# A change to a kernel

A Trainium2 kernel in Tile for eight cores. Each change is traced through the code before it is run; then its result is given, and at the end why.

## The inputs

From the reference program:

~~~python
kernel_name = 'mk_conv_attn_hybrid_d2_conv_nchw128_f0d9c6'
~~~

The reference program's inputs, by name, type and shape, before any split over the cores:

~~~text
x: bfloat16 [4, 128, 64, 64]
L0_conv_Wq: bfloat16 [64, 128]
L0_conv_sq: bfloat16 [64]
L0_conv_bq: bfloat16 [64]
L0_conv_Wk: bfloat16 [64, 128]
L0_conv_sk: bfloat16 [64]
L0_conv_bk: bfloat16 [64]
L0_conv_Wvg: bfloat16 [256, 128]
L0_conv_svg: bfloat16 [256]
L0_conv_bvg: bfloat16 [256]
L0_conv_Wp: bfloat16 [128, 128]
L0_conv_sp: bfloat16 [128]
L0_conv_bp: bfloat16 [128]
L1_attn_W: bfloat16 [128, 128]
L1_attn_b: bfloat16 [128]
L1_ffn_W: bfloat16 [128, 128]
L1_ffn_V: bfloat16 [128, 128]
L1_ffn_gamma: bfloat16 [128]
L1_ffn_beta: bfloat16 [128]
~~~

## The kernel

This version passes the check below. Parts that the changes do not touch are left out, as marked.

~~~python
import contextlib
import ml_dtypes
import numpy as np
import concourse.bass as bass
import concourse.tile as tile
from concourse import mybir
from concourse.libnrt import (
    PhysicalAddress,
    get_dma_mask_from_physical,
    logical_to_physical_core_id,
)
F32 = mybir.dt.float32
BF = mybir.dt.bfloat16
AF = mybir.ActivationFunctionType
ALU = mybir.AluOpType
GROUPS = [list(range(8))]
P = 128
NARMS = 512
SHIFT_B = 64.0
WARM = 6
LCH = 4
SUM_LO = 1e-30
SUM_HI = 1e30
VV_MAX = 1.25
def input_shard_spec():
    return {}
def _target(arm, rank, limit=16):
    lg = arm.logical - arm.logical % 8 + rank
    phys = logical_to_physical_core_id(lg, arm.node_id_4, trn_type="TRN2")
    mask = get_dma_mask_from_physical(arm.pa.phys, phys)
    engines = [e for e in range(16) if mask >> e & 1][:limit]
    assert len(engines) == limit
    pa = PhysicalAddress.from_phys(phys, node_id=arm.node_id_4)
    return pa.pnc, pa.rid, sum(1 << e for e in engines)
def fallback(tc, x, out, *, wqT, wkT, wvgT, wpT, w1, w2, vT, rowt, qk4, ones_bf, mhalf, consts, ident_bf, identg, gam, bet):
    nc = tc.nc
    v, a, pe, gp = nc.vector, nc.scalar, nc.tensor, nc.gpsimd
    X = mybir.AxisListType.X
    ident = consts[:, 0:128]
    with contextlib.ExitStack() as st:
# ... lines 41 to 44 left out
        t2T = big.tile([P, 4, 4096], F32, name="f_t2T")
        x2T = big.tile([P, 4, 4096], BF, name="f_x2T")
        bst = big.tile([P, 128, 6], F32, name="f_bst")
        w2T = big.tile([P, P], BF, name="f_w2T")
        def psum(dt=F32):
            return pss.tile([P, 512 if dt == F32 else 1024], dt, name="fs", tag="fs")
        def rsqrt(dst, var, eps):
            v.tensor_scalar(out=dst, in0=var, scalar1=eps, scalar2=None, op0=ALU.add)
            gp.tensor_tensor(out=dst, in0=dst, in1=mhalf[:, 0:1], op=ALU.pow)
        def layer_norm(src, dst):
            s6 = wk_.tile([P, 6], F32, name="fs6")
            mv = wk_.tile([P, 2], F32, name="fmv")
            rs = wk_.tile([P, 1], F32, name="frs")
            v.bn_stats(out=s6[:], in_=src)
            v.bn_aggr(out=mv[:], in_=s6[:])
            rsqrt(rs[:], mv[:, 1:2], 1e-5)
            v.tensor_scalar(out=dst, in0=src, scalar1=mv[:, 0:1], scalar2=rs[:], op0=ALU.subtract, op1=ALU.mult)
        def transposed(src, dst):
            t = psum(BF)
            pe.transpose(out=t[:, 0:128], in_=src, identity=ident_bf[:])
            v.tensor_copy(out=dst, in_=t[:, 0:128])
        def attend(q, keys, vals):
            m8 = wk_.tile([P, 8], F32, name="fm8")
# ... lines 68 to 71 left out
            nm = wk_.tile([P, 1], F32, name="fnm")
            v.tensor_reduce(out=nm[:], in_=m8[:], axis=X, op=ALU.max)
            v.tensor_scalar(out=nm[:], in0=nm[:], scalar1=-1.0, scalar2=None, op0=ALU.mult)
            o = pso.tile([P, 512], F32, name="fo", tag="fo")
            for c in range(8):
                s = psum()
                pe.matmul(s[:], lhsT=q, rhs=keys[:, c * 512 : (c + 1) * 512], start=True, stop=True)
                p = wk_.tile([P, 512], BF, name="fp")
# ... lines 80 to 83 left out
                pT = wk_.tile([P, 512], BF, name="fpT")
# ... lines 85 to 90 left out
            oc = wk_.tile([P, 129], F32, name="foc")
            v.tensor_copy(out=oc[:], in_=o[:, 0:129])
            r = wk_.tile([P, 1], F32, name="fr")
# ... lines 94 to 96 left out
        with tc.sbuf_pool(name="fbat", bufs=1) as bat:
            xk = bat.tile([P, 4096], BF, name="f_x")
            xn = bat.tile([P, 4096], BF, name="f_xn")
            q2T = xn
            qf = bat.tile([P, 4096], BF, name="f_q")
            kf = bat.tile([P, 4096], BF, name="f_k")
            va = bat.tile([P, 32, 132], BF, name="f_v")
            ga = bat.tile([P, 32, P], BF, name="f_g")
            t1 = bat.tile([P, 32, P], F32, name="f_t1")
            xl = bat.tile([P, 32, 132], BF, name="f_xl")
            gst = bat.tile([P, 8, 6], F32, name="f_gst")
            gm = bat.tile([P, 8], F32, name="f_gm")
            v.memset(va[:], 1.0)
            v.memset(xl[:], 1.0)
            with tc.For_i(0, 4, 1) as b:
# ... lines 112 to 133 left out
                for t in range(32):
# ... lines 135 to 138 left out
                    tmp = wk_.tile([P, P], BF, name="ftmp")
                    a.activation(tmp[:], s[:, 128:256], AF.Tanh, scale=0.5)
                    v.tensor_scalar(out=ga[:, t, :], in0=tmp[:], scalar1=0.25, scalar2=0.25, op0=ALU.mult, op1=ALU.add)
                with tc.For_i(0, 32, 1) as qt:
                    oc, r = attend(qf[0:64, bass.ds(qt * 128, 128)], kf[0:64, :], va)
                    tm = wk_.tile([P, P], BF, name="ftm")
                    v.tensor_scalar(out=tm[:], in0=oc[:, 0:128], scalar1=r[:, 0:1], scalar2=1.0, op0=ALU.mult, op1=ALU.add)
                    v.tensor_tensor(out=tm[:], in0=tm[:], in1=ga[:, bass.ds(qt, 1), :].rearrange("p t c -> p (t c)"), op=ALU.mult)
                    gT = wk_.tile([P, P], BF, name="fgT")
# ... lines 148 to 152 left out
                    tt = wk_.tile([P, P], F32, name="ftt")
                    v.tensor_copy(out=tt[:], in_=y[:, 0:128])
                    v.tensor_copy(out=t1[:, bass.ds(qt, 1), :].rearrange("p t c -> p (t c)"), in_=tt[:])
                    xx = wk_.tile([P, P], BF, name="fxx")
                    layer_norm(tt[:], xx[:])
                    v.tensor_copy(out=xl[:, bass.ds(qt, 1), 0:128].rearrange("p t c -> p (t c)"), in_=xx[:])
                    xT = wk_.tile([P, P], BF, name="fxT")
# ... lines 160 to 163 left out
                with tc.For_i(0, 32, 1) as qt:
                    oc, r = attend(q2T[:, bass.ds(qt * 128, 128)], q2T, xl)
                    t2 = wk_.tile([P, P], F32, name="ft2")
# ... lines 167 to 170 left out
                    xx = wk_.tile([P, P], BF, name="fxx2")
                    layer_norm(t2[:], xx[:])
                    xT = wk_.tile([P, P], BF, name="fxT2")
# ... lines 174 to 182 left out
        with tc.sbuf_pool(name="fscan", bufs=1) as sc:
            ys = sc.tile([P, 4097, 4], BF, name="f_ys")
            bn = sc.tile([P, 6], F32, name="f_bn")
            dg = sc.tile([P, P], BF, name="f_dg")
            w2aT = sc.tile([P, P], BF, name="f_w2aT")
# ... lines 188 to 196 left out
            with tc.For_i(0, 4096, 64) as t0:
                wx = wk_.tile([P, 4, 64], BF, name="fwx")
                v.tensor_copy(out=wx[:], in_=x2T[:, :, bass.ds(t0, 64)])
                y = wk_.tile([P, 65, 4], BF, name="fy")
# ... lines 201 to 207 left out
            for b in range(4):
                for c in range(0, 4096, 1024):
                    ob = wk_.tile([P, 1024], BF, name="fob")
                    v.tensor_tensor(out=ob[:], in0=t2T[:, b, c : c + 1024], in1=ys[:, 1 + c : 1025 + c, b], op=ALU.add)
                    nc.sync.dma_start(out=out[b, :, :, :].rearrange("c h w -> c (h w)")[:, c : c + 1024], in_=ob[:])
def kernel(tc, ins, outs):
# ... lines 214 to 218 left out
    gp = nc.gpsimd
# ... lines 220 to 227 left out
    seldram = nc.inline_tensor(np.tile(sel_np.reshape(1, 72), (P, 1)), name="sel_tab")
    outer = contextlib.ExitStack()
    ctx = contextlib.ExitStack()
    with outer, ctx:
        keep = outer.enter_context(tc.sbuf_pool(name="keep", bufs=1))
        cst = ctx.enter_context(tc.sbuf_pool(name="cst", bufs=1))
        wrk = ctx.enter_context(tc.sbuf_pool(name="wrk", bufs=3))
# ... lines 235 to 237 left out
        ps_o = ctx.enter_context(tc.psum_pool(name="ps_o", bufs=1))
        pid = nc.partition_id()
        batch = pid // 2
        half = pid % 2
        xk = cst.tile([P, 4096], BF, name="xk")
        consts = keep.tile([P, 384], F32, name="consts")
        mhalf0 = cst.tile([P, 1], F32, name="mhalf0")
# ... lines 245 to 252 left out
        def load(name, src, shape, eng):
            t = (keep if name in ("w1", "w2", "gam", "bet") else cst).tile(shape, BF, name="in_" + name)
            eng.dma_start(out=t[:], in_=src)
            return t
        col = lambda ap: ap.rearrange("(p one) -> p one", one=1)
        row = lambda ap: ap.rearrange("(one p) -> one p", one=1)
        warm = cst.tile([P, 1], F32, name="warm")
        a.activation(warm[:], mhalf0[:], AF.Exp)
        ident_bf = keep.tile([P, P], BF, name="ident_bf")
        rowt = keep.tile([1, 1024], BF, name="rowt")
        def load_row(name, c0, eng):
            n = ins[name].shape[0]
            eng.dma_start(out=rowt[0:1, c0 : c0 + n], in_=row(ins[name]))
# ... lines 266 to 276 left out
        wp = load("wp", ins["L0_conv_Wp"][:, :], [P, P], nc.sync)
# ... lines 278 to 282 left out
        selt = cst.tile([P, 9], F32, name="selt")
        nc.sync.dma_start(out=selt[:], in_=seldram[:, bass.ds(pid * 9, 9)])
        odd = selt[:, 8:9]
        VS = 132
        KVW = 512 + 4 * VS
        ones_bf = keep.tile([P, P], BF, name="ones_bf")
        ones32 = cst.tile([P, P], F32, name="ones32")
        gp.memset(ones32[:], 1.0)
        mhalf = keep.tile([P, 4], F32, name="mhalf")
        wkT = keep.tile([P, 2, P], BF, name="wkT")
        va = cst.tile([P, 32, VS], BF, name="va")
        kv_own = [cst.tile([P, KVW], BF, name=f"kvown{g}") for g in range(4)]
        kv_oth = [cst.tile([P, KVW], BF, name=f"kvoth{g}") for g in range(4)]
        bshift = cst.tile([P, 1], F32, name="bshift")
        v.memset(mhalf[:], -0.5)
        v.memset(ones_bf[:], 1.0)
        v.memset(wkT[:], 0.0)
        gp.memset(va[:, :, 128:129], 1.0)
        gp.memset(bshift[:], -SHIFT_B)
        for g in range(4):
            gp.memset(kv_own[g][:, 512:].rearrange("p (t c) -> p t c", c=VS)[:, :, 128:VS], 1.0)
        def psum(name, dt=F32):
            return ps_s.tile([P, 1024 if dt == F32 else 2048], dt, name=name, tag="s")
        gst = cst.tile([P, 5, 6], F32, name="gst")
        gacc = cst.tile([P, 4], F32, name="gacc")
        junk = cst.tile([P, 1024], BF, name="junk")
        for i, cs in enumerate((slice(2048, 3072), slice(3584, 4096))):
            n = cs.stop - cs.start
            a.activation(junk[:, 0:n], xk[:, cs], AF.Copy, accum_out=gacc[:, 2 * i : 2 * i + 1])
            a.activation(junk[:, 0:n], xk[:, cs], AF.Square, accum_out=gacc[:, 2 * i + 1 : 2 * i + 2])
        for i, c in enumerate((0, 1, 2, 3, 6)):
            v.bn_stats(out=gst[:, i, :], in_=xk[:, c * 512 : (c + 1) * 512])
        gmv = cst.tile([P, 2], F32, name="gmv")
        v.bn_aggr(out=gmv[:], in_=gst[:].rearrange("p a b -> p (a b)"))
        v.scalar_tensor_tensor(out=gmv[:, 1:2], in0=gmv[:, 0:1], scalar=gmv[:, 0:1], in1=gmv[:, 1:2], op0=ALU.mult, op1=ALU.add)
        pg = psum("pg")
        pe.matmul(pg[:, 0:2], lhsT=consts[:, 256:384], rhs=gacc[:, 0:2], start=True, stop=False)
        pe.matmul(pg[:, 0:2], lhsT=consts[:, 128:256], rhs=gmv[:], start=False, stop=False)
        pe.matmul(pg[:, 0:2], lhsT=consts[:, 256:384], rhs=gacc[:, 2:4], start=False, stop=True)
        gm = cst.tile([P, 4], F32, name="gm")
        v.tensor_copy(out=gm[:, 0:2], in_=pg[:, 0:2])
        v.scalar_tensor_tensor(out=gm[:, 2:3], in0=gm[:, 0:1], scalar=gm[:, 0:1], in1=gm[:, 1:2], op0=ALU.mult, op1=ALU.subtract)
        v.tensor_scalar(out=gm[:, 2:3], in0=gm[:, 2:3], scalar1=-1.0, scalar2=1e-5, op0=ALU.mult, op1=ALU.add)
        gp.tensor_tensor(out=gm[:, 3:4], in0=gm[:, 2:3], in1=mhalf[:, 0:1], op=ALU.pow)
        xn = [cst.tile([P, 512], BF, name=f"xn{i}") for i in range(8)]
        def xnorm(i, eng=v):
            eng.tensor_scalar(
                out=xn[i][:], in0=xk[:, i * 512 : (i + 1) * 512],
                scalar1=gm[:, 0:1], scalar2=gm[:, 3:4], op0=ALU.subtract, op1=ALU.mult,
            )
        def xn_tile(t):
            return xn[t // 4][:, (t % 4) * 128 : (t % 4 + 1) * 128]
        qk4 = keep.tile([P, 4], F32, name="qk4")
        bbc = cst.tile([P, 768], F32, name="bbc")
        wqT = keep.tile([P, P], BF, name="wqT")
        wvgT = keep.tile([P, 256], BF, name="wvgT")
        wpT = keep.tile([P, P], BF, name="wpT")
        w2p = keep.tile([P, P], BF, name="w2p")
        w2T = cst.tile([P, P], BF, name="w2T")
        vT = keep.tile([P, P], BF, name="vT")
        pw = psum("pw", BF)
        pe.transpose(out=pw[:, 0:64], in_=wq[:], identity=ident_bf[0:64, 0:64])
        pe.transpose(out=pw[:, 64:128], in_=wk[:], identity=ident_bf[0:64, 0:64])
        for j in range(2):
            pe.transpose(out=pw[:, 128 * (j + 1) : 128 * (j + 2)], in_=wvg[:, j, :], identity=ident_bf[:])
        v.tensor_copy(out=wqT[:].rearrange("p (z c) -> p z c", z=2), in_=pw[:, 0:64].unsqueeze(1).to_broadcast([P, 2, 64]))
        v.tensor_copy(out=wkT[:].rearrange("p a (z c) -> p (a z) c", z=2)[:, 0:4:3, :], in_=pw[:, 64:128].unsqueeze(1).to_broadcast([P, 2, 64]))
        pb = psum("pb")
        for k in range(2):
            c1 = min(1024, 256 + 512 * (k + 1))
            pe.matmul(pb[:, 512 * k : 512 * k + c1 - 256 - 512 * k], lhsT=ones_bf[0:1, :], rhs=rowt[0:1, 256 + 512 * k : c1], start=True, stop=True)
        v.tensor_copy(out=bbc[:], in_=pb[:, 0:768])
        pc = psum("pc")
        for k in range(4):
            for r in (0, 64):
                pe.matmul(pc[r : r + 64, k : k + 1], lhsT=rowt[0:1, 64 * k : 64 * k + 64], rhs=ones_bf[0:1, 0:1], start=True, stop=True, skip_group_check=True)
        v.tensor_copy(out=qk4[:], in_=pc[:, 0:4])
        v.tensor_scalar(out=qk4[:, 0:3:2], in0=qk4[:, 0:3:2], scalar1=0.125, scalar2=None, op0=ALU.mult)
        v.tensor_tensor(out=wvgT[:], in0=pw[:, 128:384], in1=bbc[:, 256:512], op=ALU.mult)
        qd = [cst.tile([P, 512], BF, name=f"qd{g}") for g in range(4)]
        kp = [cst.tile([P, 512], BF, name=f"kp{i}") for i in range(4)]
        ga = cst.tile([P, 16, P], BF, name="ga")
        def qproj(g):
            t = psum(f"pq{g}")
            pe.matmul(t[:, 0:512], lhsT=wqT[:], rhs=xn[g][:], start=True, stop=True)
            v.tensor_scalar(out=qd[g][:], in0=t[:, 0:512], scalar1=qk4[:, 2:3], scalar2=qk4[:, 0:1], op0=ALU.mult, op1=ALU.add)
        def kproj(i):
            t = psum(f"pk{i}")
            pe.matmul(t[:, 0:512], lhsT=wkT[:, 0, :], rhs=xn[i][:], start=True, stop=False)
            pe.matmul(t[:, 0:512], lhsT=wkT[:, 1, :], rhs=xn[4 + i][:], start=False, stop=True)
            if i == 0:
                a.activation(kp[i][:], t[:, 0:512], AF.Identity, bias=qk4[:, 1:2], scale=qk4[:, 3:4])
            else:
                v.tensor_scalar(out=kp[i][:], in0=t[:, 0:512], scalar1=qk4[:, 3:4], scalar2=qk4[:, 1:2], op0=ALU.mult, op1=ALU.add)
        def proj8(name, tiles, w0, pe_bias=False):
            t = psum(name)
            if pe_bias:
                for k in range(2):
                    pe.matmul(
                        t[:, 512 * k : 512 * k + 512].rearrange("p (t c) -> p t c", c=128), lhsT=ones_bf[0:1, :],
                        rhs=rowt[0:1, 256 + w0 : 256 + w0 + 128].unsqueeze(1).to_broadcast([1, 4, 128]), start=True, stop=False, skip_group_check=True,
                    )
            for n, tt in enumerate(tiles):
                pe.matmul(t[:, n * 128 : (n + 1) * 128], lhsT=xn_tile(tt), rhs=wvgT[:, w0 : w0 + 128], start=(n % 4 == 0 and not pe_bias), stop=True, skip_group_check=True)
            if pe_bias:
                return t[:].rearrange("p (t c) -> p t c", c=128)
            h = wr2.tile([P, 8, P], F32, name="hvg")
            v.tensor_tensor(
                out=h[:], in0=t[:].rearrange("p (t c) -> p t c", c=128),
                in1=bbc[:, w0 : w0 + 128].unsqueeze(1).to_broadcast([P, 8, 128]), op=ALU.add,
            )
            return h[:]
        va4 = va[:].rearrange("p (z t) c -> p z t c", z=2)
        def vproj(i):
            h = proj8(f"pv{i}", [4 * i + n for n in range(4)] + [16 + 4 * i + n for n in range(4)], 0, i == 0)
            a.activation(va4[:, :, 4 * i : 4 * i + 4, 0:128], h.rearrange("p (z t) c -> p z t c", z=2), AF.Tanh, scale=0.5)
        def gproj(i):
            h = proj8(f"pg{i}", [8 * i + n for n in range(8)], 128)
            tmp = wr2.tile([P, 8, P], BF, name="gtmp")
            a.activation(tmp[:], h, AF.Tanh, scale=0.5)
            v.tensor_scalar(out=ga[:, 8 * i : 8 * i + 8, :], in0=tmp[:], scalar1=0.25, scalar2=0.25, op0=ALU.mult, op1=ALU.add)
        def late_weights():
            v.tensor_scalar(out=w2p[:], in0=w2[:], scalar1=w2[:, 127:128], scalar2=None, op0=ALU.subtract)
            t = psum("pw3", BF)
            pe.transpose(out=t[:, 0:128], in_=wp[:], identity=ident_bf[:])
            pe.transpose(out=t[:, 128:256], in_=w2p[:], identity=ident_bf[:])
            pe.transpose(out=t[:, 256:384], in_=vv[:], identity=ident_bf[:])
            v.tensor_tensor(out=wpT[:], in0=t[:, 0:128], in1=bbc[:, 640:768], op=ALU.mult)
            v.tensor_copy(out=w2T[:], in_=t[:, 128:256])
            v.tensor_copy(out=vT[:], in_=t[:, 256:384])
            t = psum("pvv")
            pe.matmul(t[:, 0:128], lhsT=vv[:], rhs=vv[:], start=True, stop=True)
            v.tensor_reduce(out=vflag[:], in_=t[:, 0:128], axis=mybir.AxisListType.X, op=ALU.add, apply_absolute_value=True)
            v.tensor_scalar(out=vflag[:], in0=vflag[:], scalar1=VV_MAX, scalar2=None, op0=ALU.is_gt)
            v.tensor_scalar(out=identg[:], in0=ident, scalar1=gam[:, 0:1], scalar2=None, op0=ALU.mult)
        bcol = cst.tile([P, P], BF, name="bcol")
        gp.memset(bcol[:], 0.0)
        identg = keep.tile([P, P], F32, name="identg")
        sums = cst.tile([P, 32], F32, name="sums")
        vflag = cst.tile([P, 1], F32, name="vflag")
        flag_mine = cst.tile([P, 2], F32, name="flag_mine")
        flag_all = cst.tile([P, 8, 2], F32, name="flag_all")
        SW = 9 + WARM // 2
        stat_mine = cst.tile([P, SW], F32, name="stat_mine")
        gp.memset(stat_mine[:], 0.0)
        stat_all = cst.tile([P, 8, SW], F32, name="stat_all")
        outg = [cst.tile([P, 8, 512], BF, name=f"outg{g}") for g in range(4)]
        t1 = cst.tile([P, 16, P], F32, name="t1")
        t2T = cst.tile([P, 2048], F32, name="t2T")
        x2T = cst.tile([P, 8 + 2048], BF, name="x2T")
        gp.memset(x2T[:], 1.0)
        bst = cst.tile([P, 6, 6], F32, name="bst")
        shared = [t[:] for t in kv_oth] + [stat_all[:], flag_all[:]] + [t[:] for t in outg]
        cc = ctx.enter_context(tc.collective(replica_groups=GROUPS, shared_outs=shared, sems=10))
        def rsqrt_ln(src4, st, mv, rs, eps):
            n = len(src4)
            for s in range(n):
                v.bn_stats(out=st[:, s, :], in_=src4[s])
            for s in range(n):
                v.bn_aggr(out=mv[:, s, :], in_=st[:, s, :])
            v.tensor_scalar(out=rs[:, 0:n], in0=mv[:, 0:n, 1], scalar1=eps, scalar2=None, op0=ALU.add)
            gp.tensor_tensor(out=rs[:, 0:n], in0=rs[:, 0:n], in1=mhalf[:, 0:n], op=ALU.pow)
        def layer_norm(src4, eps, dst4):
            st = wrk.tile([P, 4, 6], F32, name="lnst")
            mv = wrk.tile([P, 4, 2], F32, name="lnmv")
            rs = wrk.tile([P, 4], F32, name="lnrs")
            rsqrt_ln(src4, st, mv, rs, eps)
            for s in range(len(src4)):
                v.tensor_scalar(out=dst4[s], in0=src4[s], scalar1=mv[:, s, 0:1], scalar2=rs[:, s : s + 1], op0=ALU.subtract, op1=ALU.mult)
        def epi_a(g, o):
            oc = wrk.tile([P, 4, VS], F32, name="oc")
            for h in range(2):
                v.tensor_copy(out=oc[:, 2 * h : 2 * h + 2, 0:129], in_=o[h][:, 0 : 2 * VS].rearrange("p (t c) -> p t c", c=VS)[:, :, 0:129])
            gp.tensor_copy(out=sums[:, 4 * g : 4 * g + 4], in_=oc[:, :, 128])
            rs = wrk.tile([P, 4], F32, name="rsa")
            gt = wrk.tile([P, 4, P], BF, name="gated")
            tm = wrk.tile([P, 4, P], BF, name="tma")
            v.reciprocal(out=rs[:], in_=oc[:, :, 128])
            for s in range(4):
                v.tensor_scalar(out=tm[:, s, :], in0=oc[:, s, 0:128], scalar1=rs[:, s : s + 1], scalar2=1.0, op0=ALU.mult, op1=ALU.add)
            v.tensor_tensor(out=gt[:], in0=tm[:], in1=ga[:, g * 4 : g * 4 + 4, :], op=ALU.mult)
            yield
            yield
            tp = psum(f"tpa{g}", BF)
            for s in range(4):
                pe.transpose(out=tp[:, s * 128 : (s + 1) * 128], in_=gt[:, s, :], identity=ident_bf[:])
            gT = wrk.tile([P, 512], BF, name="gT")
            v.tensor_copy(out=gT[:], in_=tp[:, 0:512])
            yield
            y = psum(f"ya{g}")
            for s in range(4):
                tt = g * 4 + s
                os_ = y[:, s * 128 : (s + 1) * 128]
                pe.matmul(os_, lhsT=xk[:, tt * 128 : (tt + 1) * 128], rhs=ident_bf[:], start=(s == 0), stop=False, skip_group_check=True)
                pe.matmul(os_, lhsT=gT[:, s * 128 : (s + 1) * 128], rhs=wpT[:], start=False, stop=True, skip_group_check=True)
            v.tensor_tensor(
                out=t1[:, g * 4 : g * 4 + 4, :], in0=y[:, 0:512].rearrange("p (t c) -> p t c", c=128),
                in1=bbc[:, 512:640].unsqueeze(1).to_broadcast([P, 4, 128]), op=ALU.add,
            )
            kv = kv_own[g]
            vv_ = kv[:, 512:].rearrange("p (t c) -> p t c", c=VS)
            layer_norm([t1[:, g * 4 + s, :] for s in range(4)], 1e-5, [vv_[:, s, 0:128] for s in range(4)])
            yield
            yield
            yield
            tp = psum(f"tpb{g}", BF)
            for s in range(4):
                pe.transpose(out=tp[:, s * 128 : (s + 1) * 128], in_=vv_[:, s, 0:128], identity=ident_bf[:])
            xT = wrk.tile([P, 512], BF, name="xT")
            v.tensor_copy(out=xT[:], in_=tp[:, 0:512])
# ... lines 493 to 496 left out
            for arm in tc.SwitchCoreId([mybir.EngineType.Pool], n=NARMS):
                pnc, rid, mask = _target(arm, (arm.logical % 8) ^ 1)
                cc.remote_dma(kv_oth[g][:], kv[:], remote_sem=cc.sems[g], pid=pnc, routing_id=rid, dma_engine_mask=mask)
            cc.wait_inc(cc.sems[g], 16, acquire=[kv_oth[g][:]])
            yield
        def epi_b(g, o, subs, slot):
            n = len(subs)
            s0 = g * 4 + subs[0]
            c0 = s0 * 128
            oc = wrk.tile([P, 4, VS], F32, name="oc")
            for h in range(len(o)):
                m = n // len(o)
                v.tensor_copy(out=oc[:, m * h : m * h + m, 0:129], in_=o[h][:, 0 : m * VS].rearrange("p (t c) -> p t c", c=VS)[:, :, 0:129])
            gp.tensor_copy(out=sums[:, 16 + s0 : 16 + s0 + n], in_=oc[:, 0:n, 128])
            rs = wrk.tile([P, 4], F32, name="rsb")
            t2 = wrk.tile([P, 4, P], F32, name="t2")
            v.reciprocal(out=rs[:, 0:n], in_=oc[:, 0:n, 128])
            for s in range(n):
                v.scalar_tensor_tensor(out=t2[:, s, :], in0=oc[:, s, 0:128], scalar=rs[:, s : s + 1], in1=t1[:, s0 + s, :], op0=ALU.mult, op1=ALU.add)
            x2 = wrk.tile([P, 4, P], BF, name="x2")
            layer_norm([t2[:, s, :] for s in range(n)], 1e-5, [x2[:, s, :] for s in range(n)])
            yield
            yield
            tp = psum(f"tpc{s0}", BF)
            for s in range(n):
                pe.transpose(out=tp[:, s * 128 : (s + 1) * 128], in_=x2[:, s, :], identity=ident_bf[:])
            v.tensor_copy(out=x2T[0:127, WARM + c0 : WARM + c0 + n * 128], in_=tp[0:127, 0 : n * 128])
            yield
            wx = psum(f"wx{s0}")
            pe.matmul(wx[:, 0 : n * 128], lhsT=w2T[:], rhs=x2T[:, WARM + c0 : WARM + c0 + n * 128], start=True, stop=True)
            v.bn_stats(out=bst[:, slot, :] if slot < 6 else stat_mine[:, 3:9], in_=wx[:, 0 : n * 128])
            yield
            tq = psum(f"tpd{s0}")
            for s in range(n):
                pe.transpose(out=tq[:, s * 128 : (s + 1) * 128], in_=t2[:, s, :], identity=ident)
            v.tensor_copy(out=t2T[:, c0 : c0 + n * 128], in_=tq[:, 0 : n * 128])
            yield
        pend = []
        def advance(n=1):
            for _ in range(n):
                for it in list(pend):
                    try:
                        next(it)
                    except StopIteration:
                        pend.remove(it)
        def front_a(g, j):
            s = psum(f"sa{g}_{j}")
            for k in range(2):
                r = slice(64 * k, 64 * k + 64)
                pe.matmul(s[:, k * 512 : (k + 1) * 512], lhsT=kp[j // 4][r, (j % 4) * 128 : (j % 4 + 1) * 128], rhs=qd[g][r, :], start=True, stop=True)
            p = ptp.tile([P, 1024], BF, name="pa", tag="p")
            a.activation(p[:], s[:], AF.Exp)
            return p
        def kv_tile(i):
            src = (kv_own, kv_oth)[i // 4 % 2][i // 8]
            s = i % 4
            return src[:, s * 128 : (s + 1) * 128], src[:, 512 + s * VS : 512 + s * VS + 129]
        def front_b(g, j):
            s = psum(f"sb{g}_{j}")
            for k in range(2):
                pe.matmul(s[:, k * 512 : (k + 1) * 512], lhsT=kv_tile(2 * j + k)[0], rhs=kv_own[g][:, 0:512], start=True, stop=True)
            p = ptp.tile([P, 1024], BF, name="pb", tag="p")
            a.activation(p[:], s[:], AF.Exp, bias=bshift[:, 0:1])
            return p
        def new_o(nm):
            return [ps_o.tile([P, 512], F32, name=f"o{h}{nm}", tag=f"o{h}") for h in range(2)]
        def av(o, p, vt, first, last):
            for s in range(4):
                pe.matmul(
                    o[s // 2][:, (s % 2) * VS : (s % 2) * VS + 129], lhsT=p[:, s * 128 : (s + 1) * 128], rhs=vt,
                    start=(first and s % 2 == 0), stop=last, skip_group_check=True,
                )
        probs = {}
        xnorm(0, v)
        xnorm(4, v)
        qproj(0)
        kproj(0)
        with tc.manual_schedule(engines={mybir.EngineType.PE}):
            probs["a", 0, 0] = front_a(0, 0)
            probs["a", 0, 1] = front_a(0, 1)
            vproj(0)
            for i in (1, 5, 2, 6, 3, 7):
                xnorm(i)
            hooks = {
                (0, 0): [lambda: kproj(1), lambda: vproj(1)],
                (0, 1): [lambda: kproj(2), lambda: vproj(2)],
                (0, 2): [lambda: kproj(3), lambda: vproj(3)],
                (0, 4): [lambda: qproj(1), lambda: gproj(0)],
                (0, 5): [late_weights],
                (0, 6): [lambda: gproj(1)],
                (1, 3): [lambda: qproj(2)],
                (2, 3): [lambda: qproj(3)],
            }
            for g in range(4):
                o = new_o(f"a{g}")
                for b in range(8):
                    for j in (2 * b + 2, 2 * b + 3):
                        gg, jj = g + j // 16, j % 16
# ... lines 595 to 605 left out
        LEAD = 17
        fronts = [(g, j) for g in range(4) for j in range(16)]
        nf = 0
        def run_fronts(upto):
            nonlocal nf
            while nf < min(upto, len(fronts)):
                probs[("b",) + fronts[nf]] = front_b(*fronts[nf])
                nf += 1
        run_fronts(2)
        for g in range(3):
            o = new_o(f"b{g}")
            for j in range(16):
# ... lines 618 to 621 left out
                for k in range(2):
                    av(o, p[:, k * 512 : (k + 1) * 512], kv_tile(2 * j + k)[1], j == 0 and k == 0, j == 15 and k == 1)
                advance(2 if g == 0 else (j % 2))
            pend.append(epi_b(g, o, [0, 1, 2, 3], g))
        run_fronts(64)
        for s in range(4):
            o = ps_o.tile([P, 512], F32, name=f"ol{s}", tag=f"o{s % 2}")
# ... lines 629 to 631 left out
                    o[:, 0:129], lhsT=p[:, (i % 2) * 512 + s * 128 : (i % 2) * 512 + (s + 1) * 128], rhs=kv_tile(i)[1],
                    start=(i == 0), stop=(i == 31),
                )
                if i % 8 == 7:
                    advance()
            pend.append(epi_b(3, [o], [s], 3 + s))
        while pend:
            advance()
        bmv = cst.tile([P, 2], F32, name="bmv")
        v.bn_aggr(out=bmv[:], in_=bst[:].rearrange("p a b -> p (a b)"))
        v.memset(stat_mine[:, 0:1], 1920.0)
        v.tensor_copy(out=stat_mine[:, 1:2], in_=bmv[:, 0:1])
        v.tensor_scalar(out=stat_mine[:, 2:3], in0=bmv[:, 1:2], scalar1=1920.0, scalar2=None, op0=ALU.mult)
        v.tensor_copy(out=stat_mine[0:127, 9:SW].bitcast(BF), in_=x2T[0:127, 2048 : 2048 + WARM])
        cc.remote_dma_broadcast_einops(stat_all[:], stat_mine[:], remote_sem=cc.sems[4], repeat="R p f -> S p R f")
        cc.wait_inc(cc.sems[4], 16, acquire=[stat_all[:]])
        bsum = cst.tile([P, 8], F32, name="bsum")
        w2aT = cst.tile([P, P], BF, name="w2aT")
        dg = cst.tile([P, P], BF, name="dg")
        v.bn_aggr(out=bsum[:, 0:2], in_=stat_all[:, :, 0:9])
        v.tensor_scalar(out=bsum[:, 2:3], in0=bsum[:, 1:2], scalar1=1e-5, scalar2=None, op0=ALU.add)
        gp.tensor_tensor(out=bsum[:, 3:4], in0=bsum[:, 2:3], in1=mhalf[:, 0:1], op=ALU.pow)
        v.tensor_scalar(out=dg[:], in0=identg[:], scalar1=bsum[:, 3:4], scalar2=None, op0=ALU.mult)
        pwa = psum("pwa")
        pe.matmul(pwa[:, 0:128], lhsT=w2p[:], rhs=dg[:], start=True, stop=False)
        v.tensor_scalar(out=bsum[:, 4:5], in0=gam[:], scalar1=bsum[:, 3:4], scalar2=-1.0, op0=ALU.mult, op1=ALU.mult)
        v.scalar_tensor_tensor(out=bcol[:, 127:128], in0=bsum[:, 0:1], scalar=bsum[:, 4:5], in1=bet[:], op0=ALU.mult, op1=ALU.add)
        pe.matmul(pwa[:, 0:128], lhsT=bcol[:], rhs=ident_bf[:], start=False, stop=True)
        v.tensor_copy(out=w2aT[:], in_=pwa[:, 0:128])
        hx = cst.tile([P, WARM, 8], F32, name="hx")
        v.tensor_tensor(
            out=hx[:], in0=stat_all[:, :, 9:SW].bitcast(BF).rearrange("p r f -> p f r"),
            in1=selt[:, 0:8].unsqueeze(1).to_broadcast([P, WARM, 8]), op=ALU.mult,
        )
        with nc.allow_low_precision("one summand is nonzero"):
            v.tensor_reduce(out=x2T[0:127, 0:WARM], in_=hx[0:127, :, :], axis=mybir.AxisListType.X, op=ALU.add)
        fl = cst.tile([P, 32], F32, name="fl")
        v.tensor_scalar(out=fl[:], in0=sums[:], scalar1=SUM_LO, scalar2=SUM_HI, op0=ALU.max, op1=ALU.min)
        v.tensor_tensor(out=fl[:], in0=fl[:], in1=sums[:], op=ALU.not_equal)
        v.tensor_reduce(out=flag_mine[:, 0:1], in_=fl[:], axis=mybir.AxisListType.X, op=ALU.max)
        v.tensor_copy(out=flag_mine[:, 1:2], in_=vflag[:])
        cc.remote_dma_broadcast_einops(flag_all[:], flag_mine[:], remote_sem=cc.sems[9], repeat="R p f -> S p R f")
        cc.wait_inc(cc.sems[9], 16, acquire=[flag_all[:]])
        NB = 512 // LCH
        y = []
        for blk in range(4):
            t = wrk.tile([P, NB], BF, name=f"y{blk}", tag=f"y{blk}")
            gp.memset(t[:], 0.5)
            y.append(t)
        x2v = x2T[:].rearrange("p (t l) -> p t l", l=LCH)
        def step(blk, st):
            s = psum(f"rn{st}_{blk}")
            c0 = blk * NB + st // LCH
            pe.matmul(s[:, 0:NB], lhsT=w2aT[:], rhs=x2v[:, c0 : c0 + NB, st % LCH], start=True, stop=False)
            pe.matmul(s[:, 0:NB], lhsT=vT[:], rhs=y[blk][:], start=False, stop=True)
            yn = wrk.tile([P, NB], BF, name=f"y{blk}", tag=f"y{blk}")
            a.activation(yn[:], s[:, 0:NB], AF.Sigmoid)
            if blk == 0 and st < WARM and (WARM - 1 - st) % LCH == 0:
                cf = (WARM - 1 - st) // LCH
                v.tensor_scalar(out=yn[:, cf : cf + 1], in0=yn[:, cf : cf + 1], scalar1=odd[:, 0:1], scalar2=None, op0=ALU.mult)
            y[blk] = yn
            if st >= WARM:
                j = st - WARM
                tview = t2T[:, blk * 512 : (blk + 1) * 512].rearrange("p (t l) -> p t l", l=LCH)[:, :, j]
                oview = outg[blk][:, 0, :].rearrange("p (t l) -> p t l", l=LCH)[:, :, j]
                v.tensor_tensor(out=oview, in0=tview, in1=yn[:], op=ALU.add)
        def finish():
            engs = [mybir.EngineType.Pool, mybir.EngineType.SP, mybir.EngineType.Activation]
            qs = (nc.sync, nc.scalar)
            for arm in tc.SwitchCoreId(engs, n=NARMS):
                r = arm.logical % 8
                if r == 0:
                    for blk in range(4):
                        dst = out[0, :, :, :].rearrange("c (z k h) w -> z k c (h w)", z=2, k=4)
                        qs[blk % 2].dma_start(out=dst[0, blk], in_=outg[blk][:, 0, :])
                    for blk in range(4):
                        cc.wait_inc(cc.sems[5 + blk], 56, acquire=[outg[blk][:, 1:8, :]])
                        qs[blk % 2].dma_start(out=dst[1, blk], in_=outg[blk][:, 1, :])
                        for b in range(1, 4):
                            dst2 = out[b, :, :, :].rearrange("c (z k h) w -> k c z (h w)", z=2, k=4)[blk]
                            qs[(b + blk) % 2].dma_start(out=dst2, in_=outg[blk][:, 2 * b : 2 * b + 2, :])
                else:
                    for blk in range(4):
                        pnc, rid, mask = _target(arm, 0, 8)
                        cc.remote_dma(outg[blk][:, r, :], outg[blk][:, 0, :], remote_sem=cc.sems[5 + blk], pid=pnc, routing_id=rid, dma_engine_mask=mask)
        E = mybir.EngineType
        with tc.manual_schedule(engines={E.PE, E.Activation, E.DVE, E.Pool, E.SP}):
            for st in range(WARM + LCH):
                for blk in range(4):
                    step(blk, st)
            finish()
            fsum = cst.tile([P, 1], F32, name="fsum")
            fint = cst.tile([P, 1], mybir.dt.int32, name="fint")
            v.tensor_reduce(out=fsum[:], in_=flag_all[:].rearrange("p r f -> p (r f)"), axis=mybir.AxisListType.X, op=ALU.add)
            pf = psum("pf")
            pe.matmul(pf[:, 0:1], lhsT=ones32[:], rhs=fsum[:], start=True, stop=True)
            v.tensor_copy(out=fint[:], in_=pf[:, 0:1])
            unsafe = nc.values_load(fint[0:1, 0:1], min_val=0, max_val=4096)
        ctx.close()
        with tc.If(unsafe > 0):
            fallback(
                tc, x, out, wqT=wqT, wkT=wkT, wvgT=wvgT, wpT=wpT, w1=w1, w2=w2, vT=vT, rowt=rowt, qk4=qk4,
                ones_bf=ones_bf, mhalf=mhalf, consts=consts, ident_bf=ident_bf, identg=identg, gam=gam, bet=bet,
            )
~~~

## The check

Each version is built for the chip and then run in the instruction-level simulator with its race detector on. The run must end, and the outputs must be finite and agree with the reference within bounds. A version can fail by a data race, a semaphore race, a deadlock, NaN or inf, wrong values, a read of memory that it has not written, or a refusal by the build. The simulator fills memory that was never written with NaN and refuses most reads of bytes that still belong to an earlier tile. Tile gives a tile its slot at its first write; tiles of one tag take their slots in the order in which the code first writes them, while other ready work may be reordered; a deadlock over slots is found when the kernel is built.

## Change 1, to the kernel above

~~~diff
--- before.py
+++ after.py
@@ -351,7 +351,7 @@
         for k in range(2):
             c1 = min(1024, 256 + 512 * (k + 1))
             pe.matmul(pb[:, 512 * k : 512 * k + c1 - 256 - 512 * k], lhsT=ones_bf[0:1, :], rhs=rowt[0:1, 256 + 512 * k : c1], start=True, stop=True)
-        v.tensor_copy(out=bbc[:], in_=pb[:, 0:768])
+        a.copy(bbc[:], pb[:, 0:768])
         pc = psum("pc")
         for k in range(4):
             for r in (0, 64):
@@ -365,15 +365,15 @@
         def qproj(g):
             t = psum(f"pq{g}")
             pe.matmul(t[:, 0:512], lhsT=wqT[:], rhs=xn[g][:], start=True, stop=True)
+            if g == 0:
+                a.activation(qd[g][:], t[:, 0:512], AF.Identity, bias=qk4[:, 0:1], scale=qk4[:, 2:3])
+                return
             v.tensor_scalar(out=qd[g][:], in0=t[:, 0:512], scalar1=qk4[:, 2:3], scalar2=qk4[:, 0:1], op0=ALU.mult, op1=ALU.add)
         def kproj(i):
             t = psum(f"pk{i}")
             pe.matmul(t[:, 0:512], lhsT=wkT[:, 0, :], rhs=xn[i][:], start=True, stop=False)
             pe.matmul(t[:, 0:512], lhsT=wkT[:, 1, :], rhs=xn[4 + i][:], start=False, stop=True)
-            if i == 0:
-                a.activation(kp[i][:], t[:, 0:512], AF.Identity, bias=qk4[:, 1:2], scale=qk4[:, 3:4])
-            else:
-                v.tensor_scalar(out=kp[i][:], in0=t[:, 0:512], scalar1=qk4[:, 3:4], scalar2=qk4[:, 1:2], op0=ALU.mult, op1=ALU.add)
+            v.tensor_scalar(out=kp[i][:], in0=t[:, 0:512], scalar1=qk4[:, 3:4], scalar2=qk4[:, 1:2], op0=ALU.mult, op1=ALU.add)
         def proj8(name, tiles, w0, pe_bias=False):
             t = psum(name)
             if pe_bias:
@@ -401,13 +401,15 @@
             tmp = wr2.tile([P, 8, P], BF, name="gtmp")
             a.activation(tmp[:], h, AF.Tanh, scale=0.5)
             v.tensor_scalar(out=ga[:, 8 * i : 8 * i + 8, :], in0=tmp[:], scalar1=0.25, scalar2=0.25, op0=ALU.mult, op1=ALU.add)
+        def wp_weights():
+            t = psum("pw3", BF)
+            pe.transpose(out=t[:, 0:128], in_=wp[:], identity=ident_bf[:])
+            v.tensor_tensor(out=wpT[:], in0=t[:, 0:128], in1=bbc[:, 640:768], op=ALU.mult)
         def late_weights():
             v.tensor_scalar(out=w2p[:], in0=w2[:], scalar1=w2[:, 127:128], scalar2=None, op0=ALU.subtract)
-            t = psum("pw3", BF)
-            pe.transpose(out=t[:, 0:128], in_=wp[:], identity=ident_bf[:])
+            t = psum("pw4", BF)
             pe.transpose(out=t[:, 128:256], in_=w2p[:], identity=ident_bf[:])
             pe.transpose(out=t[:, 256:384], in_=vv[:], identity=ident_bf[:])
-            v.tensor_tensor(out=wpT[:], in0=t[:, 0:128], in1=bbc[:, 640:768], op=ALU.mult)
             v.tensor_copy(out=w2T[:], in_=t[:, 128:256])
             v.tensor_copy(out=vT[:], in_=t[:, 256:384])
             t = psum("pvv")
@@ -433,7 +435,7 @@
         gp.memset(x2T[:], 1.0)
         bst = cst.tile([P, 6, 6], F32, name="bst")
         shared = [t[:] for t in kv_oth] + [stat_all[:], flag_all[:]] + [t[:] for t in outg]
-        cc = ctx.enter_context(tc.collective(replica_groups=GROUPS, shared_outs=shared, sems=10))
+        cc = ctx.enter_context(tc.collective(replica_groups=GROUPS, shared_outs=shared, sems=11))
         def rsqrt_ln(src4, st, mv, rs, eps):
             n = len(src4)
             for s in range(n):
@@ -503,16 +505,21 @@
             n = len(subs)
             s0 = g * 4 + subs[0]
             c0 = s0 * 128
-            oc = wrk.tile([P, 4, VS], F32, name="oc")
-            for h in range(len(o)):
-                m = n // len(o)
-                v.tensor_copy(out=oc[:, m * h : m * h + m, 0:129], in_=o[h][:, 0 : m * VS].rearrange("p (t c) -> p t c", c=VS)[:, :, 0:129])
-            gp.tensor_copy(out=sums[:, 16 + s0 : 16 + s0 + n], in_=oc[:, 0:n, 128])
             rs = wrk.tile([P, 4], F32, name="rsb")
             t2 = wrk.tile([P, 4, P], F32, name="t2")
-            v.reciprocal(out=rs[:, 0:n], in_=oc[:, 0:n, 128])
+            if n == 1:
+                ov, den = o[0][:, 0:128].unsqueeze(1), o[0][:, 128:129]
+                v.tensor_copy(out=sums[:, 16 + s0 : 17 + s0], in_=den)
+            else:
+                oc = wrk.tile([P, 4, VS], F32, name="oc")
+                m = n // len(o)
+                for h in range(len(o)):
+                    v.tensor_copy(out=oc[:, m * h : m * h + m, 0:129], in_=o[h][:, 0 : m * VS].rearrange("p (t c) -> p t c", c=VS)[:, :, 0:129])
+                ov, den = oc[:, :, 0:128], oc[:, 0:n, 128]
+                gp.tensor_copy(out=sums[:, 16 + s0 : 16 + s0 + n], in_=den)
+            v.reciprocal(out=rs[:, 0:n], in_=den)
             for s in range(n):
-                v.scalar_tensor_tensor(out=t2[:, s, :], in0=oc[:, s, 0:128], scalar=rs[:, s : s + 1], in1=t1[:, s0 + s, :], op0=ALU.mult, op1=ALU.add)
+                v.scalar_tensor_tensor(out=t2[:, s, :], in0=ov[:, s, :], scalar=rs[:, s : s + 1], in1=t1[:, s0 + s, :], op0=ALU.mult, op1=ALU.add)
             x2 = wrk.tile([P, 4, P], BF, name="x2")
             layer_norm([t2[:, s, :] for s in range(n)], 1e-5, [x2[:, s, :] for s in range(n)])
             yield
@@ -566,26 +573,36 @@
                     o[s // 2][:, (s % 2) * VS : (s % 2) * VS + 129], lhsT=p[:, s * 128 : (s + 1) * 128], rhs=vt,
                     start=(first and s % 2 == 0), stop=last, skip_group_check=True,
                 )
+        def keep_warm(n, rhs, tag):
+            t = ps_o.tile([P, 512], F32, name="idle" + tag, tag="o0")
+            for _ in range(n):
+                pe.matmul(t[:, 0 : rhs.free_size()], lhsT=ones_bf[:], rhs=rhs, start=True, stop=True)
         probs = {}
         xnorm(0, v)
         xnorm(4, v)
         qproj(0)
         kproj(0)
+        keep_warm(9, xk[:, 3072:3584], "h")
         with tc.manual_schedule(engines={mybir.EngineType.PE}):
             probs["a", 0, 0] = front_a(0, 0)
             probs["a", 0, 1] = front_a(0, 1)
-            vproj(0)
             for i in (1, 5, 2, 6, 3, 7):
                 xnorm(i)
+            kproj(1)
+            vproj(0)
             hooks = {
-                (0, 0): [lambda: kproj(1), lambda: vproj(1)],
-                (0, 1): [lambda: kproj(2), lambda: vproj(2)],
-                (0, 2): [lambda: kproj(3), lambda: vproj(3)],
-                (0, 4): [lambda: qproj(1), lambda: gproj(0)],
-                (0, 5): [late_weights],
-                (0, 6): [lambda: gproj(1)],
-                (1, 3): [lambda: qproj(2)],
-                (2, 3): [lambda: qproj(3)],
+                (0, 0): [lambda: vproj(1)],
+                (0, 1): [lambda: kproj(2)],
+                (0, 2): [lambda: vproj(2)],
+                (0, 3): [lambda: kproj(3)],
+                (0, 4): [lambda: vproj(3)],
+                (0, 5): [lambda: qproj(1)],
+                (0, 6): [lambda: gproj(0)],
+                (0, 7): [wp_weights],
+                (1, 5): [lambda: qproj(2)],
+                (2, 2): [lambda: gproj(1)],
+                (2, 5): [lambda: qproj(3)],
+                (3, 2): [late_weights],
             }
             for g in range(4):
                 o = new_o(f"a{g}")
@@ -635,8 +652,10 @@
                 if i % 8 == 7:
                     advance()
             pend.append(epi_b(3, [o], [s], 3 + s))
+        keep_warm(24, kv_own[0][:, 0:256], "t0")
         while pend:
             advance()
+        keep_warm(10, x2T[:, WARM + 1792 : WARM + 2048], "t1")
         bmv = cst.tile([P, 2], F32, name="bmv")
         v.bn_aggr(out=bmv[:], in_=bst[:].rearrange("p a b -> p (a b)"))
         v.memset(stat_mine[:, 0:1], 1920.0)
@@ -645,6 +664,7 @@
         v.tensor_copy(out=stat_mine[0:127, 9:SW].bitcast(BF), in_=x2T[0:127, 2048 : 2048 + WARM])
         cc.remote_dma_broadcast_einops(stat_all[:], stat_mine[:], remote_sem=cc.sems[4], repeat="R p f -> S p R f")
         cc.wait_inc(cc.sems[4], 16, acquire=[stat_all[:]])
+        keep_warm(14, stat_all[:].rearrange("p r f -> p (r f)").bitcast(BF), "t2")
         bsum = cst.tile([P, 8], F32, name="bsum")
         w2aT = cst.tile([P, P], BF, name="w2aT")
         dg = cst.tile([P, P], BF, name="dg")
@@ -670,8 +690,8 @@
         v.tensor_tensor(out=fl[:], in0=fl[:], in1=sums[:], op=ALU.not_equal)
         v.tensor_reduce(out=flag_mine[:, 0:1], in_=fl[:], axis=mybir.AxisListType.X, op=ALU.max)
         v.tensor_copy(out=flag_mine[:, 1:2], in_=vflag[:])
-        cc.remote_dma_broadcast_einops(flag_all[:], flag_mine[:], remote_sem=cc.sems[9], repeat="R p f -> S p R f")
-        cc.wait_inc(cc.sems[9], 16, acquire=[flag_all[:]])
+        cc.remote_dma_broadcast_einops(flag_all[:], flag_mine[:], remote_sem=cc.sems[10], repeat="R p f -> S p R f")
+        cc.wait_inc(cc.sems[10], 16, acquire=[flag_all[:]])
         NB = 512 // LCH
         y = []
         for blk in range(4):
@@ -694,26 +714,27 @@
                 j = st - WARM
                 tview = t2T[:, blk * 512 : (blk + 1) * 512].rearrange("p (t l) -> p t l", l=LCH)[:, :, j]
                 oview = outg[blk][:, 0, :].rearrange("p (t l) -> p t l", l=LCH)[:, :, j]
-                v.tensor_tensor(out=oview, in0=tview, in1=yn[:], op=ALU.add)
+                (gp if blk == 3 else v).tensor_tensor(out=oview, in0=tview, in1=yn[:], op=ALU.add)
+        pieces = [(0, 0, 256), (0, 256, 256), (1, 0, 512), (2, 0, 512), (3, 0, 512)]
         def finish():
             engs = [mybir.EngineType.Pool, mybir.EngineType.SP, mybir.EngineType.Activation]
             qs = (nc.sync, nc.scalar)
+            rows = out.rearrange("b c (z h) w -> b c z (h w)", z=2)
             for arm in tc.SwitchCoreId(engs, n=NARMS):
                 r = arm.logical % 8
                 if r == 0:
                     for blk in range(4):
-                        dst = out[0, :, :, :].rearrange("c (z k h) w -> z k c (h w)", z=2, k=4)
-                        qs[blk % 2].dma_start(out=dst[0, blk], in_=outg[blk][:, 0, :])
-                    for blk in range(4):
-                        cc.wait_inc(cc.sems[5 + blk], 56, acquire=[outg[blk][:, 1:8, :]])
-                        qs[blk % 2].dma_start(out=dst[1, blk], in_=outg[blk][:, 1, :])
+                        qs[blk % 2].dma_start(out=rows[0, :, 0, 512 * blk : 512 * blk + 512], in_=outg[blk][:, 0, :])
+                    for i, (blk, c0, n) in enumerate(pieces):
+                        cc.wait_inc(cc.sems[5 + i], 56, acquire=[outg[blk][:, 1:8, c0 : c0 + n]])
+                        t0 = 512 * blk + c0
+                        qs[i % 2].dma_start(out=rows[0, :, 1, t0 : t0 + n], in_=outg[blk][:, 1, c0 : c0 + n])
                         for b in range(1, 4):
-                            dst2 = out[b, :, :, :].rearrange("c (z k h) w -> k c z (h w)", z=2, k=4)[blk]
-                            qs[(b + blk) % 2].dma_start(out=dst2, in_=outg[blk][:, 2 * b : 2 * b + 2, :])
+                            qs[(b + i) % 2].dma_start(out=rows[b, :, :, t0 : t0 + n], in_=outg[blk][:, 2 * b : 2 * b + 2, c0 : c0 + n])
                 else:
-                    for blk in range(4):
+                    for i, (blk, c0, n) in enumerate(pieces):
                         pnc, rid, mask = _target(arm, 0, 8)
-                        cc.remote_dma(outg[blk][:, r, :], outg[blk][:, 0, :], remote_sem=cc.sems[5 + blk], pid=pnc, routing_id=rid, dma_engine_mask=mask)
+                        cc.remote_dma(outg[blk][:, r, c0 : c0 + n], outg[blk][:, 0, c0 : c0 + n], remote_sem=cc.sems[5 + i], pid=pnc, routing_id=rid, dma_engine_mask=mask)
         E = mybir.EngineType
         with tc.manual_schedule(engines={E.PE, E.Activation, E.DVE, E.Pool, E.SP}):
             for st in range(WARM + LCH):
~~~

### Trace

1. Hunks in order.
- `bbc` is evacuated from `pb` by `a.copy`.
- `qproj(0)` uses an activation; `kproj` always uses `v.tensor_scalar`.
- `late_weights` is split: `wp_weights` writes `wpT` from tile `pw3`; the rest uses `pw4` columns 128:384.
- `sems=11`.
- `epi_b` with `n == 1` reads `o[0]` in PSUM directly, and Vector writes `sums`.
- `keep_warm` is new, with a PSUM tile of tag `o0`. It is called with "h", "t0", "t1" and "t2".
- Order of `vproj`, `kproj` and the hooks.
- The flag broadcast moves to `sems[10]`.
- Block 3's output add moves to GpSimd.
- `finish` sends five pieces on `sems[5..9]` and uses a `rows` view.

2. `a.copy(bbc[:], pb[:, 0:768])`: the two matmuls fill `pb` columns 0:512 and 512:768, and ScalarE may read PSUM. Output is fp32 SBUF. Closed. `qproj(0)`: `scale=qk4[:, 2:3]`, `bias=qk4[:, 0:1]` are [P,1] fp32 columns, already scaled by 0.125 through `qk4[:, 0:3:2]`. `func(scale * in + bias)` equals the multiply and add it replaces.

3. Are keys ready before the fronts? At g=0 trip b, fronts j=2b+2 and 2b+3 use `kp[j // 4]`. b=0: j=2,3, `kp[0]`. b=1: j=4,5, `kp[1]`, and `kproj(1)` comes before the loop, after the `xnorm` calls for 1 and 5. b=3: j=8, `kp[2]` from hook (0,1). b=5: j=12, `kp[3]` from hook (0,3). Each is at least one trip early.

4. Are values ready? `vproj(i)` writes tiles 4i..4i+3 and 16+4i..; keys j pair tile j with 16+j. Tile j=4 cannot be consumed before its front at b=1, and `vproj(1)` is at (0,0). j=8 has its front at b=3 with `vproj(2)` at (0,2). j=12 has its front at b=5 with `vproj(3)` at (0,4). The exact `av` lines are left out, but an `av` needs the probabilities of its own front, so the order holds.

5. Queries: `qproj(1)` at (0,5), and the front for g=1, j=0 comes at g=0, b=7. `qproj(2)` at (1,5) and `qproj(3)` at (2,5) lead in the same way. Gates: `gproj(0)` at (0,6) writes `ga` 0:8, read in `epi_a(0)` and `epi_a(1)`. `gproj(1)` at (2,2) writes 8:16, first read by group 2's epilogue, which needs that group's finished `o`. Good.

6. Weights: `wpT` is first read in `epi_a(0)`, after group 0's accumulation; `wp_weights` runs at (0,7). `epi_a`'s append is in the left-out lines, but it takes the completed `o`, and two yields and a transpose phase precede the `wpT` matmul. `w2T`, `vT`, `w2p`, `vflag`, `identg` are read from `epi_b` on or later, and `late_weights` is at (3,2). In `pw4` only columns 128:384 are written and only those are read.

7. `epi_b`, n=1: `ov = o[0][:, 0:128].unsqueeze(1)` is [P,1,128], so `ov[:, 0, :]` is [P,128]. `den` is [P,1]. The fused op has `in0` in PSUM and `scalar` and `in1` in SBUF. The Trainium skill's PSUM page allows VectorE one PSUM tensor input, so this is legal. Columns 0:129 were written by the matmuls. `sums` columns 28..31 each get one writer.

8. Could holding `o` in PSUM longer deadlock tags o0/o1? `ol0` (o0) is read by the generator started at the first `advance()` of s=1, i=7; `ol2` (o0) starts after that. `ol2`'s reads are traced at s=3, i=7, before `keep_warm(24, ..., "t0")` first writes its o0 tile. `ol3` is on o1, and its epilogue starts later without touching o0. No cycle.

9. "h" is written before `new_o("a0")` takes o0; its only accessors are its matmuls, so it is released after them. "t1" follows "t0", "t2" follows "t1". Each matmul is start and stop, at most 512 fp32, one bank. The tiles are never read.

10. Semaphores: `sems[0..3]` for kv, 4 for statistics, 5..9 for pieces i=0..4, 10 for flags. All distinct, eleven in total. Each piece receives 7 senders × 8 engines = 56, matching `wait_inc(..., 56, ...)`. Acquired columns equal the sent columns.

11. `rows`: (z h) with w gives 2048 columns per half. `rows[0, :, 0, 512*blk:...]` is the same set as k=blk. `rows[b, :, :, t0:t0+n]` is [128,2,n] against `outg[blk][:, 2*b:2*b+2, ...]`. Pieces cover 0:256, 256:512 of block 0 and 0:512 of 1, 2, 3. GpSimd's add for blk 3 has only SBUF operands, `t2T`, `yn`, `outg[3]`. Legal.

12. What do the `keep_warm` matmuls read? "h": `xk[:, 3072:3584]`, also read by `bn_stats` chunk 6. "t0": `kv_own[0][:, 0:256]`, genuine bf16. "t1": `x2T[:, 1798:2054]`, with rows 0..126 copied and row 127 left at 1.0. All are finite bf16.

13. "t2": `stat_all[:].rearrange("p r f -> p (r f)").bitcast(BF)`. SW = 9 + 6//2 = 12, so 8×12 = 96 fp32 become 192 bf16 columns, which fit the tile. All bytes are written: `gp.memset(stat_mine[:], 0.0)` covers the source before the broadcast, and `cc.wait_inc(cc.sems[4], 16, ...)` precedes the read. So it is not an unwritten read. Are the values finite as bf16?

14. Columns 9:12 hold real bf16 pairs. Columns 0:9 hold fp32 statistics: `1920.0`, `bmv` mean, variance × 1920, and the six `bn_stats` values of slot 6. A little-endian fp32 splits into a high half, a truncated bf16, and a low half made of the 16 lowest mantissa bits. Read as bf16, that low half is Inf or NaN when its bits 14..7 are all ones, 1 in 256 for arbitrary mantissas.

15. Counts such as 1920.0 have zero low halves. Means and spreads do not: at least the two from `bmv`, and several from `stat_mine[:, 3:9]`. With two alone, 2 × 8 ranks × 128 partitions = 2048 low halves, about 8 expected with a full exponent; with six it is about 24. The chance of none is below 0.1 percent.

16. The matmul multiplies by `ones_bf` and sums over 128 partitions, so one NaN or Inf in a column makes that whole PSUM column non-finite, on all 128 rows. The passing code bitcasts only `stat_all[:, :, 9:SW]`, the part that really holds bf16. Does the NaN reach `out`? The "t2" tile is never read and no later tile takes tag o0, so the outputs stay clean; the fault is a non-finite value produced on the way.

17. Weighing: ordering, slots, semaphores and output indices close. The one place that does not is `keep_warm(14, stat_all[...].bitcast(BF), "t2")`, which almost surely puts NaN or Inf into PSUM on every schedule. If intermediates are checked, that instruction stops the run; if only outputs are, the version would pass. The forecast is a failure by NaN on the way.

Verdict before the run: it produces NaN or inf (chance of passing: 32 in 100).

### Result

The version produced NaN or inf.

~~~text
concourse.bass_interp.WorkerFailure: Worker process crashed during simulation: 1 (exit code 1), 4 (exit code 1), 5 (exit code 1), 6 (exit code 1), 7 (exit code 1), 8 (exit code 1)
Worker 1 raised bass_rust.NonfiniteError: stat_all_269 has 33 nan elements, 0.13427734375%
(The other workers' errors are in this exception's `raised`, and on stderr.)
~~~

## Trying a fix

Steps 13 to 16 found this: "t2" reads `stat_all` fp32 statistics as bf16. The 33 NaN at 0.13427734375% imply 24576 elements, exactly 128 × 192, that view. The repair reads them as fp32, with stationary `ones32`; the other `keep_warm` operands are genuine bf16.

~~~diff
--- before.py
+++ after.py
@@ -574,8 +574,8 @@
                     start=(first and s % 2 == 0), stop=last, skip_group_check=True,
                 )
-        def keep_warm(n, rhs, tag):
+        def keep_warm(n, rhs, tag, lhs=ones_bf):
             t = ps_o.tile([P, 512], F32, name="idle" + tag, tag="o0")
             for _ in range(n):
-                pe.matmul(t[:, 0 : rhs.free_size()], lhsT=ones_bf[:], rhs=rhs, start=True, stop=True)
+                pe.matmul(t[:, 0 : rhs.free_size()], lhsT=lhs[:], rhs=rhs, start=True, stop=True)
         probs = {}
         xnorm(0, v)
@@ -665,5 +665,5 @@
         cc.remote_dma_broadcast_einops(stat_all[:], stat_mine[:], remote_sem=cc.sems[4], repeat="R p f -> S p R f")
         cc.wait_inc(cc.sems[4], 16, acquire=[stat_all[:]])
-        keep_warm(14, stat_all[:].rearrange("p r f -> p (r f)").bitcast(BF), "t2")
+        keep_warm(14, stat_all[:].rearrange("p r f -> p (r f)"), "t2", ones32)
         bsum = cst.tile([P, 8], F32, name="bsum")
         w2aT = cst.tile([P, P], BF, name="w2aT")
~~~

Columns 0:9 are finite fp32 statistics. Columns 9:12 hold pairs of finite bf16 values, and such a pair read as fp32 takes its exponent from the finite high half. Both operands become fp32, as in the `pf` matmul, and 96 columns fit one bank. The wait on `sems[4]` still orders the read. The remaining risk is a later fault in the flag broadcast, the GpSimd add or the five pieces, which the stop may have hidden; those closed in the trace. Chance of passing: 86 in 100.

The patched version passed the check.

The run confirms that the fp32 reading with `ones32` removes the refused operand, and it showed no further fault; the patched version was not run on a chip. The patch cures the fault: every value that "t2" reads is now finite. All 14 matmuls and their place after the statistics stay. It gives up only the bf16 operands of "t2". Another place to mend is the operand itself, cut to columns `9:SW`, which hold packed bf16.

## Why change 1 failed

Arithmetic on a bitcast to bf16 that reads both halves of each word has meaningful operands only over words that hold packed bf16; the low half of an fp32 word is raw mantissa bits, which can read as NaN or Inf. That comes from the number format and the code, and that the operand is refused comes from the message. Before the change, the only bitcast read of `stat_all` took columns `9:SW`, and `bn_aggr` read 0:9 as fp32.

On a chip only the checker objects: the "t2" tile is read by no printed line, so its NaN columns reach no output.

The trace in hindsight. The forecast was right. Steps 13 to 16 decided it: the bitcast over all of `stat_all`, the low half of each fp32 word, and the discarded tile.

The message settles step 17's open "if intermediates are checked": they are, and the name `stat_all_269` puts the stop at the operand read rather than at the PSUM result. Steps 3 to 6 took the hook keys as (group, trip), and step 6 the place where `epi_a` starts, from lines left out. The patched version keeps those hooks, the semaphores and the pieces, so its pass closes those doubts for the simulator.

To carry over. When a compute instruction reads a buffer through `.bitcast`, even a filler matmul whose result is discarded, check that the bits of every column are finite values in the dtype read: low halves of fp32 words read as bf16 can be NaN, and the simulator refused such an operand here.
